# A change to a kernel

A Trainium2 kernel in raw Bass. Each change is traced through the code before it is run; then its result is given, and at the end why.

## The inputs

From the reference program:

~~~python
kernel_name = 'mk_recurrent_d1_jaxref_r4_e06a55'
~~~

The reference program's inputs, by name, type and shape:

~~~text
L0_attn_x: float32 [2, 2048, 256]
L0_attn_Wq: float32 [256, 256]
L0_attn_bq: float32 [256]
L0_attn_Wk: float32 [256, 256]
L0_attn_bk: float32 [256]
L0_attn_Wv: float32 [256, 256]
L0_attn_bv: float32 [256]
L0_attn_Wo: float32 [256, 256]
L0_attn_bo: float32 [256]
L0_attn_relative_k: float32 [511, 16]
L0_attn_relative_v: float32 [511, 16]
L0_ffn_in_proj_w: float32 [768, 256]
L0_ffn_in_proj_b: float32 [768]
L0_ffn_out_proj_w: float32 [256, 256]
L0_ffn_out_proj_b: float32 [256]
L0_ffn_ln1_g: float32 [256]
L0_ffn_ln1_b: float32 [256]
L0_ffn_ln2_g: float32 [256]
L0_ffn_ln2_b: float32 [256]
L0_ffn_wg: float32 [256, 8]
L0_ffn_w1: float32 [8, 256, 1024]
L0_ffn_b1: float32 [8, 1024]
L0_ffn_w2: float32 [8, 1024, 256]
L0_ffn_b2: float32 [8, 256]
~~~

## The kernel

This version passes the check below. Parts that the changes do not touch are left out, as marked.

~~~python
from contextlib import ExitStack
import concourse.bass as bass
from concourse import mybir
F32 = mybir.dt.float32
# ... lines 5 to 10 stand in the diff
AX_X = mybir.AxisListType.X
ds = bass.ds
P = 128
B, L, D = 2, 2048, 256
TOK = B * L
NT = TOK // P
H, DK = 16, 16
HH = H // 2
NC = B * 2
NI = L // P
W = HH * P
MAXLEN = 256
REL = 2 * MAXLEN - 1
EPS = 1e-5
FH, FHD = 4, 64
E, FF, CAP = 8, 1024, TOK // 8
# ... lines 27 to 34 stand in the diff
TSW = SPAN - 7
TVU = SPAN - P + 1
# ... lines 37 to 43 stand in the diff
START = 1
def start_counts(nc, sems):
    with nc.Block() as block:
        @block.sync
        def _(sp):
            for s in sems.values():
                sp.sem_inc(s, START)
def phase_project(nc, ins, dr, sem, sb, ps):
# ... lines 52 to 55 left out
    cst = sb("cst1", [P, C_N])
# ... lines 57 to 72 left out
    tp = ps("tp", [P, 2, CH * P])
# ... lines 74 to 77 left out
    S = {n: sem("a_" + n) for n in (
        "weights xload stats aggr eps std rstd normed kept tp_done xT proj qf p0 r1 p1 p2 hi lo cmm cf c0 cr1 c1 c2 vmm vout "
        "imm iout qstore0 qstore1 cstore vstore selc tabl tabl2").split()}
    start_counts(nc, S)
    with nc.Block() as block:
        @block.sync
        def _(sp):
# ... lines 85 to 90 left out
            for n, row in ((0, REL - 1), (1, 0)):
                src = bass.AP(ins["rk"].tensor, row * DK, [[1, DK], [0, HH], [1, 1]])
# ... lines 93 to 98 left out
            sp.dma_start(tk[:, mid + REL:SPAN],
                         bass.AP(rkT.tensor, REL - 1, [[REL, DK], [0, P], [1, 1]])).then_inc(S["tabl"], 16)
            tv, rv = dr["tv"], ins["rv"]
            sp.dma_start(tv[0:lo, :], bass.AP(rv.tensor, 0, [[0, lo], [1, DK]])).then_inc(S["tabl"], 16)
            sp.dma_start(tv[lo:mid, :], rv).then_inc(S["tabl"], 16)
            sp.dma_start(tv[mid:mid + REL, :], rv).then_inc(S["tabl"], 16)
            sp.dma_start(tv[mid + REL:SPAN, :],
                         bass.AP(rv.tensor, (REL - 1) * DK, [[0, P], [1, DK]])).then_inc(S["tabl"], 16)
            xv = ins["x"].rearrange("(c a p) n -> p c a n", a=CH, p=P)
            with sp.Fori(0, NCH // 2) as h:
                for u in range(2):
                    ch = h * 2 + u
                    sp.wait_ge(S["kept"], START + h * 2)
                    sp.dma_start(xc[:, u], xv[:, ds(ch, 1)].rearrange("p c a n -> p (c a) n")).then_inc(S["xload"], 16)
                    for n in range(4):
                        ready = ch * 4 + n + 1
# ... lines 115 to 122 stand in the diff
                                d = dr["qp"][ds(row, CH), q, :].rearrange("i (p l) -> p i l", l=P)
                                sp.dma_start(d, pair[:, n, q, :].rearrange("p (i l) -> p i l", l=P)).then_inc(S[f"qstore{n % 2}"], 16)
                            sp.wait_ge(S["c2"], START + ch * 2 + n + 1)
                            for q in range(PARTS):
                                for cl in range(2):
                                    d = dr["cs"][ds(row, CH), cl, q, :, :].rearrange("i h l -> h i l")
                                    sp.dma_start(d, cpart[cl * HH:(cl + 1) * HH, q, :].rearrange("h (i l) -> h i l", l=P)).then_inc(S["cstore"], 16)
                    sp.wait_ge(S["vout"], START + ch * CH + CH)
                    sp.dma_start(dr["v"].rearrange("(c a p) n -> p c a n", a=CH, p=P)[:, ds(ch, 1)].rearrange("p c a n -> p (c a) n"),
# ... lines 132 to 138 stand in the diff
        def _(dve):
            dve.wait_ge(S["weights"], START + 16 * 10)
            for n in range(2):
                nc.vector.tensor_scalar(selc[:, n, :], cst[:, C_HEAD:C_HEAD + HH], tc2[:, n:n + 1], None, ALU.mult).then_inc(S["selc"], 1)
            with dve.Fori(0, NCH // 2) as h:
                for u in range(2):
# ... lines 145 to 159 left out
                    for a in range(CH):
                        nc.vector.tensor_scalar(xnc[:, a, :], xc[:, u, a, :], mv[:, a, 0:1], rstd[:, a:a + 1],
                                                ALU.subtract, ALU.mult).then_inc(S["normed"], 1)
# ... lines 163 to 169 stand in the diff
                        else:
                            nc.vector.tensor_scalar(qf[:, n % 2, :], pq[:, n % 2, :], bqk[:, n:n + 1], DK ** -0.5,
                                                    ALU.add, ALU.mult).then_inc(S["qf"], 1)
                        dve.wait_ge(S["p0"], START + k + 1)
                        nc.vector.tensor_tensor(res[:], qf[:, n % 2, :], part[:, n % 2, 0, :], ALU.subtract).then_inc(S["r1"], 1)
                        if n < 2:
                            dve.wait_ge(S["hi"], START + ch * 2 + n + 1)
                            nc.vector.tensor_tensor(pair[:, n, 1, :], qf[:, n, :], pair[:, n, 0, :], ALU.subtract).then_inc(S["lo"], 1)
                        dve.wait_ge(S["p1"], START + k + 1)
                        nc.vector.tensor_tensor(part[:, n % 2, 2, :], res[:], part[:, n % 2, 1, :], ALU.subtract).then_inc(S["p2"], 1)
# ... lines 180 to 202 left out
        def _(act):
# ... lines 204 to 218 left out
        def _(pool):
# ... lines 220 to 223 left out
        def _(pe):
# ... lines 225 to 227 left out
            with pe.Fori(0, NCH) as ch:
                pe.wait_ge(S["normed"], START + ch * CH + CH)
                pe.wait_ge(S["xT"], START + ch * 2)
                for k in range(2):
                    for a in range(CH):
                        last = nc.tensor.transpose(tp[:, k, a * P:(a + 1) * P], xnc[:, a, k * P:(k + 1) * P], ident)
                last.then_inc(S["tp_done"], 1)
                pe.wait_ge(S["xT"], START + ch * 2 + 2)
                for n in range(4):
                    w, half = (wq, n) if n < 2 else (wk, n - 2)
                    pe.wait_ge(S["qf"], START + ch * 4 + (n - 1 if n > 1 else 0))
                    for k in range(2):
                        last = nc.tensor.matmul(pq[:, n % 2, :], w[:, k, half * P:(half + 1) * P], xT[:, k, :],
# ... lines 241 to 247 left out
                for a in range(CH):
                    pe.wait_ge(S["vout"], START + ch * CH + a)
                    for k in range(2):
                        last = nc.tensor.matmul(pv[:], xT[:, k, a * P:(a + 1) * P], wv[:, k, :], start=(k == 0), stop=(k == 1))
                    last.then_inc(S["vmm"], 1)
                    pe.wait_ge(S["iout"], START + ch * CH + a)
                    for c in range(2):
                        n = 512 if c == 0 else 256
                        for k in range(2):
                            last = nc.tensor.matmul(pi[:, c, 0:n], xT[:, k, a * P:(a + 1) * P], wi[:, k, c * 512:c * 512 + n],
                                                    start=(k == 0), stop=(k == 1))
                    last.then_inc(S["imm"], 1)
def phase_pairs(nc, ins, dr, sem, sb, ps):
# ... lines 261 to 263 left out
    cst = sb("cst2", [P, P])
# ... lines 265 to 269 left out
    pv_ = sb("pvp", [P, 2, 2, D])
# ... lines 271 to 278 left out
    tp = ps("tp2", [P, 2, 2, P])
# ... lines 280 to 282 left out
    S = {n: sem("b_" + n) for n in (
        "weights prod0 prod1 s0 s1 max diff exp sum rec prob vprod o tp oT proj z0 z1 stats aggr eps std rstd n0 n1 y1 kept "
        "ty y1T logit lout zset zeroed").split()}
# ... lines 286 to 325 left out
                    nc.vector.tensor_tensor(s[:, :, c, :], s[:, :, c, :], r[:], ALU.mult).then_inc(S["prob"], 1)
# ... lines 327 to 418 left out
    cst = sb("cst3", [P, C_N])
    mx, rec = sb("mx", [P, NT]), sb("rec", [P, NT])
# ... lines 421 to 423 left out
    loc, idx, keep, slot = sb("loc", [P, NT]), sb("idx", [P, NT]), sb("keep", [P, NT]), sb("slot", [P, NT])
# ... lines 425 to 495 left out
def phase_experts(nc, ins, dr, sem, sb, ps):
    CK = FF // P
    w1 = sb("w1e", [P, 2, CK, D])
    w2 = sb("w2e", [P, 2, CK, D])
    b1 = sb("b1e", [P, 2, CK])
    b2 = sb("b2e", [1, 2, D])
# ... lines 502 to 508 left out
    pw, pb, tp, py = ps("pw", [P, 2, 512]), ps("pb", [1, 512]), ps("tpe", [P, 2, CAP]), ps("pye", [P, 2, 512])
    S = {n: sem("d_" + n) for n in "load0 load1 const ones wmm bmm wout bout tp xT ymm yout stored".split()}
    with nc.Block() as block:
# ... lines 512 to 526 left out
        def _(pe):
            pe.wait_ge(S["const"], 16)
            pe.wait_ge(S["ones"], 1)
            for e in range(E):
# ... lines 531 to 543 left out
                for k in range(2):
                    for c in range(CK):
                        last = nc.tensor.matmul(pw[:, k, 0:D], w1[:, u, c, k * P:(k + 1) * P], w2[:, u, c, :],
# ... lines 547 to 559 left out
        def _(dve):
# ... lines 561 to 569 left out
        def _(act):
# ... lines 571 to 584 left out
def phase_gate(nc, ins, dr, sem, sb, ps):
    y1_all, gate, back_u = dr["y1_all"], dr["gate"], dr["back_u"]
    yg = sb("yg", [P, NT, D])
    g2, b2 = sb("g2", [P, D]), sb("b2ln", [P, D])
# ... lines 589 to 591 left out
    S = {n: sem("e_" + n) for n in "weights gathered z stats aggr eps std rstd n0 n1 n2 exp one rec out stored".split()}
    with nc.Block() as block:
        @block.sync
        def _(sp):
# ... lines 596 to 602 left out
        def _(pool):
# ... lines 604 to 607 left out
        def _(dve):
            dve.wait_ge(S["weights"], 32)
            dve.wait_ge(S["gathered"], 16 * NT)
            for h in range(NT // 4):
# ... lines 612 to 640 left out
                nc.vector.tensor_tensor(ez[:], z[:], ez[:], ALU.mult).then_inc(S["out"], 1)
        @block.scalar
        def _(act):
            for h in range(NT // 4):
# ... lines 645 to 647 left out
                if h:
                    act.wait_ge(S["stored"], 16 * h)
                nc.scalar.activation(ez[:], z[:], ACT.Exp, scale=-1.0).then_inc(S["exp"], 1)
def tile_at(i, k):
    if k >= 0:
        over = (i + k) // NI
        return (i + k) % NI, (2 * over if k < 3 else over + 1)
# ... lines 655 to 664 stand in the diff
    vrow = sb("vrow", [P, 4, HH * DK])
    vt = sb("vt", [P, 2, HH, 32])
# ... lines 667 to 672 stand in the diff
    cst = sb("cst6", [P, C_TRI])
    spp = ps("spp", [P, 2, 2, HH, 64])
# ... lines 675 to 703 stand in the diff
            for q in range(16):
# ... lines 705 to 760 stand in the diff
                                    start=True, stop=True)
        last.then_inc(S["mbp"], 1)
    def fold(pe, gg):
        pe.wait_ge(S["rom"], START + gg + 1)
        pe.wait_ge(S["pvs"], START + gg + 1)
        pe.wait_ge(S["normed"], START + gg)
        for h in range(HH):
            nc.tensor.matmul(otp[:, 0, :].rearrange("p (b l) -> p b l", b=16), cst[:, C_FOLD + 112 - 16 * h:C_FOLD + 240 - 16 * h],
                             rom[:, :, h, :], start=(h == 0), stop=False)
        for q in range(2):
            nc.tensor.matmul(otp[:, 0, :], cst[:, C_PICK + 64 - 64 * q:C_PICK + 192 - 64 * q], pvs[:, q, :],
                             start=False, stop=(q == 1))
        for q in range(2):
# ... lines 774 to 779 stand in the diff
        def _(sp):
            sp.dma_start(cst[:], ins["consts"][:, 0:C_TRI]).then_inc(S["tables"], 16)
# ... lines 782 to 997 stand in the diff
    x, g, y = sb("x6", [P, 2, CH, D]), sb("g6", [P, 2, CH, D]), sb("y6", [P, 2, CH, D])
    pp = ps("p6", [P, CH, 512])
    S = {n: sem("g_" + n) for n in "weights load0 load1 proj biased gated out store0 store1".split()}
    xv, gv, ov = (t.rearrange("(c a p) n -> p c a n", a=CH, p=P) for t in (ins["x"], dr["g"], ins["out"]))
    with nc.Block() as block:
        @block.sync
        def _(sp):
            sp.dma_start(wo[:], ins["woAT"].rearrange("(k p) n -> p k n", p=P)).then_inc(S["weights"], 16)
            sp.dma_start(bo[:], ins["boA"].partition_broadcast(P)).then_inc(S["weights"], 16)
            for ch in range(NCH):
# ... lines 1008 to 1017 left out
        def _(pe):
            pe.wait_ge(S["weights"], 32)
            for ch in range(NCH):
# ... lines 1021 to 1024 left out
                for a in range(CH):
                    for half in range(2):
                        last = nc.tensor.matmul(pp[:, a, 0:D], ot[:, u, half, a, :], wo[:, half, :], start=(half == 0), stop=(half == 1))
                last.then_inc(S["proj"], 1)
        @block.vector
        def _(dve):
# ... lines 1031 to 1042 left out
        def _(act):
            for ch in range(NCH):
                act.wait_ge(S["out"], ch + 1)
                act.dma_start(ov[:, ch], y[:, ch % 2]).then_inc(S[f"store{ch % 2}"], 16)
            for u in range(2):
                act.wait_ge(S[f"store{u}"], 16 * (NCH // 2))
def build(nc, ins):
    def dram(name, shape, dt=F32):
        return nc.dram_tensor(name, shape, dt, kind="Internal").ap()
    def scoped(ctx):
        def sb(name, shape, dt=F32):
            return ctx.enter_context(nc.sbuf_tensor(name, shape, dt))
        def ps(name, shape, dt=F32):
# ... lines 1056 to 1063 stand in the diff
        "tk": dram("key_table", [DK, SPAN]),
        "tv": dram("value_table", [SPAN, DK]),
        "disp": dram("dispatched", [TOK, D]),
        "yexp": dram("expert_rows", [TOK, D]),
        "g": dram("gate_rows", [TOK, D]),
        "ot": dram("attention_out", [NC * NI, P, P]),
    }
    with ExitStack() as whole:
        def sem(name):
            return whole.enter_context(nc.semaphore(name))
        with ExitStack() as gate_scope:
            sb, _ = scoped(gate_scope)
            dr["xn_all"] = dr["y1_all"] = sb("xn_all", [P, NT, D])
            dr["logits"] = sb("logits", [P, NT, E])
            dr["gate"] = sb("gate", [P, NT])
            dr["slot_u"], dr["back_u"] = sb("slot_u", [P, NT], U32), sb("back_u", [P, NT], U32)
            with ExitStack() as first:
                sb, _ = scoped(first)
# ... lines 1082 to 1092 left out
def kernel(**inputs):
# ... lines 1094 to 1099 left out
    def columns(b):
        return half_heads(b[None, :]).reshape(2, P).T
    consts = np.zeros((P, C_N), np.float32)
    p = np.arange(P)
    consts[p, C_ID + p] = 1
    consts[p, C_FOLD + 112 + p % 16] = 1
    for c in range(4):
        for d in range(DK):
            consts[32 * c + d, C_PICK + 64 + 16 * c + d] = 1
            consts[32 * c + DK, C_DEN + 64 + 16 * c + d] = 1
    consts[p, C_MASK + p // 16] = 1
    consts[p, C_MASKV + 7 - p // 16] = 1
    consts[:, C_TRI:C_TRI + P] = p[:, None] < p[None, :]
    consts[:, C_ONE:C_ONE + P] = 1
# ... lines 1114 to 1119 stand in the diff
        "wiT": a["L0_ffn_in_proj_w"].T, "woT": a["L0_ffn_out_proj_w"].T, "woAT": a["L0_attn_Wo"].T,
        "bqk": np.concatenate([columns(a["L0_attn_bq"]), columns(a["L0_attn_bk"])], 1),
        "bv": a["L0_attn_bv"], "bi": a["L0_ffn_in_proj_b"], "bo_f": a["L0_ffn_out_proj_b"], "boA": a["L0_attn_bo"],
        "rk": a["L0_attn_relative_k"], "rkT": a["L0_attn_relative_k"].T,
# ... lines 1124 to 1130 stand in the diff
    for name, v in host.items():
        arrays["in_" + name] = np.ascontiguousarray(v)
        ins[name] = nc.dram_tensor("in_" + name, v.shape, mybir.dt.from_np(v.dtype), kind="ExternalInput").ap()
    ins["out"] = nc.dram_tensor("out", (TOK, D), F32, kind="ExternalOutput").ap()
    build(nc, ins)
    r = run_bass_kernel_spmd(nc, [arrays], core_ids=[0])
    return r.results[0]["out"].reshape(B, L, D)
~~~

## The check

Each version is built for the chip and then run in the instruction-level simulator with its race detector on. The run must end, and the outputs must be finite and agree with the reference within bounds. A version can fail by a data race, a semaphore race, a deadlock, NaN or inf, wrong values, a read of memory that it has not written, or a refusal by the build. The simulator fills memory that was never written with NaN and refuses most reads of bytes that still belong to an earlier tile.

## Change 1, to the kernel above

~~~diff
--- before.py
+++ after.py
@@ -5,6 +5,7 @@
 BF16 = mybir.dt.bfloat16
 FP16 = mybir.dt.float16
 U32 = mybir.dt.uint32
+U16 = mybir.dt.uint16
 I32 = mybir.dt.int32
 ALU = mybir.AluOpType
 ACT = mybir.ActivationFunctionType
@@ -27,8 +28,12 @@
 CH = 4
 NCH = NT // CH
 BAND, HI, LO = 0, 1, 2
-KS = [0, 1, 2, -1, -2, -3, -4, -5, -6, 3, 4, 5, 6, 7, 8, 9]
-NB = 9
+USE = [0, 3, 1, 4, 2, 5, -1, 6, -2, 7, -3, 8, 9, -4, -5, -6]
+NX = 3
+LAST = USE[-NX:]
+SCORE = LAST + USE[:-NX]
+BANDS = [k for k in USE if k < 3]
+NB = len(BANDS)
 LOWEST = -6 * P - (P - 1)
 HIGHEST = 2 * P + (P - 1)
 SPAN = HIGHEST - LOWEST + 1
@@ -37,7 +42,9 @@
 TERMS = 6
 PARTS = 3
 QROWS = TERMS * DK
-ROWS = QROWS + PARTS
+ROWS = QROWS + 2 * PARTS
+K_PARTS = (0, 0, 0, 1, 1, 2)
+Q_PARTS = (0, 1, 2, 0, 1, 0)
 PAIRS = [(0, 0), (0, 1), (1, 0)]
 C_ID, C_FOLD, C_PICK, C_DEN, C_MASK, C_MASKV, C_TRI, C_ONE, C_HEAD, C_IOTA, C_CAPE = 0, 128, 368, 560, 752, 760, 768, 896, 1024, 1032, 1040
 C_N = 1048
@@ -115,8 +122,8 @@
                         sp.wait_ge(S["p2"], START + ready)
                         dst = dr["qs"] if n < 2 else dr["ks"]
                         row = (ch // 4) * (2 * NI) + (n % 2) * NI + (ch % 4) * CH
-                        for q in range(PARTS):
-                            d = dst[ds(row, CH), q * W * DK:(q + 1) * W * DK].rearrange("i (p l) -> p i l", l=P)
+                        for u6, q in enumerate(Q_PARTS if n < 2 else K_PARTS):
+                            d = dst[ds(row, CH), u6 * W * DK:(u6 + 1) * W * DK].rearrange("i (p l) -> p i l", l=P)
                             sp.dma_start(d, part[:, n % 2, q, :].rearrange("p (i l) -> p i l", l=P)).then_inc(S[f"qstore{n % 2}"], 16)
                         if n < 2:
                             for q in range(2):
@@ -132,7 +139,7 @@
                                  vs[:]).then_inc(S["vstore"], 16)
             sp.wait_ge(S["tabl"], START + 16 * 8)
             for n in range(2):
-                sp.wait_ge(S[f"qstore{n}"], START + 128 * NCH)
+                sp.wait_ge(S[f"qstore{n}"], START + 224 * NCH)
             sp.wait_ge(S["cstore"], START + 16 * 12 * NCH)
             sp.wait_ge(S["vstore"], START + 16 * NCH)
         @block.vector
@@ -163,7 +170,7 @@
                     for n in range(4):
                         k = ch * 4 + n
                         dve.wait_ge(S["proj"], START + k + 1)
-                        dve.wait_ge(S[f"qstore{n % 2}"], START + ch * 128 + (80 if n >= 2 else 0))
+                        dve.wait_ge(S[f"qstore{n % 2}"], START + ch * 224 + (128 if n >= 2 else 0))
                         dve.wait_ge(S["p2"], START + k)
                         if n < 2:
                             nc.vector.tensor_scalar(qf[:, n % 2, :], pq[:, n % 2, :], bqk[:, n:n + 1], None, ALU.add).then_inc(S["qf"], 1)
@@ -655,10 +662,10 @@
     inside = (i + k + NI) // NI
     return (i + k + NI) % NI, 1 - inside
 def phase_attend(nc, ins, dr, sem, sb, ps):
-    kst = sb("kst", [ROWS, NI, W], BF16)
-    slots = sb("slots", [P, NI, 2, HH, 64])
-    qst = sb("qst", [ROWS, 3, W], BF16)
-    qbd = sb("qbd", [P, 2, HH, P], FP16)
+    kt = sb("kt", [ROWS, 4, W], BF16)
+    slots = sb("slots", [P, NI + NX, 2, HH, 64])
+    qst = sb("qst", [ROWS, 2, W], BF16)
+    qbd = sb("qbd", [P, 2, 2, HH, P], FP16)
     tks = sb("tks", [P, 2, TSW], FP16)
     tvs = sb("tvs", [P, 2, TVU * DK], FP16)
     pp2 = sb("prob_parts", [P, 2, 2, 2, HH, 64], FP16)
@@ -667,6 +674,7 @@
     rc = sb("rc", [P, 3, DK])
     mx = sb("mxr", [P, 2, HH, 64])
     mb = sb("mb", [P, 2, HH, 64])
+    rom = sb("rom", [P, 16, HH, 8])
     mcol = sb("mcol", [P, 8])
     pvs = sb("pvs", [P, 2, P])
     otn = sb("otn", [P, P])
@@ -675,29 +683,36 @@
     ro = ps("ro", [P, 2, 8, HH, 8])
     pvp = ps("pvps", [P, 2, P])
     otp = ps("otp", [P, 2, P])
-    rom = mx[:].rearrange("p a h l -> p (a h l)").rearrange("p (b h l) -> p b h l", b=16, h=HH)
     mask = cst[:, C_MASK:C_MASK + 8]
     flat = slots[:].rearrange("p n a h l -> p (n a h l)")
     half_table = TVU * DK // 2
     tk_whole = flat[:, 0:TSW]
-    tv_whole = [flat[:, 2048:2048 + half_table]] * 2
+    tv_whole = flat[:, 2048:2048 + half_table]
+    NG = NC * NI
     S = {n: sem("f_" + n) for n in (
-        "tables preset kst q qbd_load qbd vrow0 vrow1 vrow2 vrow3 vt prob_hi prob_lo scored stored mxd turned mcol mbp mb sub prob used "
-        "split tables2 rom pvs folded rden normed otout").split()}
-    def scores(pe, gg, i, n, k, first):
-        if n == 0:
-            pe.wait_ge(S["q"], START + (gg + 1) * 16 * 4)
-            pe.wait_ge(S["qbd"], START + gg + 1)
-        if n < 2:
-            pe.wait_ge(S["mb"], START + gg)
+        "tables tables2 split preset k0 k1 k2 k3 q0 q1 qbd_load0 qbd_load1 qbd vrow0 vrow1 vrow2 vrow3 vt scored stored "
+        "mxd turned mcol mbp mb sub prob prob_hi prob_lo used rom pvs folded rden normed otout").split()}
+    def slot(g2, k):
+        if k in LAST:
+            return slots[:, LAST.index(k) * 2 + g2]
+        return slots[:, NX + USE.index(k)]
+    def used_before(gg, band):
+        return gg * NI + (USE.index(BANDS[band - 2]) + 1 if band >= 2 else 0)
+    def scores(pe, g, i, g2, m):
+        k = SCORE[m]
+        if m == 0:
+            pe.wait_ge(S[f"q{g2}"], START + (g // 2 + 1) * 48)
+            pe.wait_ge(S["qbd"], START + g + 1)
+        pe.wait_ge(S[f"k{m % 4}"], START + (g * 4 + m // 4 + 1) * 32)
+        if m < 2:
+            pe.wait_ge(S["mb"], START + g)
         else:
-            pe.wait_ge(S["stored"], START + gg * NI + n - 1)
-        j, cls = tile_at(i, k)
-        out = spp[:, n % 2]
+            pe.wait_ge(S["stored"], START + g * NI + m - 1)
+        out = spp[:, m % 2]
         def product(h):
             for half in range(2):
-                last = nc.tensor.matmul(out[:, half, h, :], kst[:, ds(j, 1), h * P:(h + 1) * P].rearrange("p a r -> p (a r)"),
-                                        qst[:, ds(cls, 1), h * P + half * 64:h * P + half * 64 + 64].rearrange("p a l -> p (a l)"),
+                last = nc.tensor.matmul(out[:, half, h, :], kt[:, m % 4, h * P:(h + 1) * P],
+                                        qst[:, g2, h * P + half * 64:h * P + half * 64 + 64],
                                         start=(h == 0), stop=(h == HH - 1), skip_group_check=True)
             return last
         def relative():
@@ -705,56 +720,52 @@
                 x0 = k * P - 8 * q - LOWEST - 7
                 for a, b in PAIRS:
                     nc.tensor.matmul(out[:, q // 8, :, (q % 8) * 8:(q % 8) * 8 + 8], tks[:, a, x0:x0 + P],
-                                     qbd[:, b, :, 8 * q:8 * q + 8], start=False, stop=False, skip_group_check=True)
+                                     qbd[:, g2, b, :, 8 * q:8 * q + 8], start=False, stop=False, skip_group_check=True)
         for h in range(HH - 1):
             product(h)
+        where_in_band(pe, i, k, relative)
+        product(HH - 1).then_inc(S["scored"], 1)
+    def where_in_band(pe, i, k, relative):
         if k == 0:
             relative()
-        elif -7 < k < 0:
-            with pe.If(i > -k - 1):
+        elif k in BANDS:
+            with pe.If(i > -k - 1 if k < 0 else i < NI - k):
                 relative()
-        elif k < 3:
-            with pe.If(i < NI - k):
-                relative()
-        product(HH - 1).then_inc(S["scored"], 1)
-    def values(pe, gg, i, n, k):
-        pe.wait_ge(S["prob"], START + gg * NI + n + 1)
-        pe.wait_ge(S["vt"], START + gg * NI + n + 1)
-        if n < NB:
-            pe.wait_ge(S["prob_lo"], START + gg * NB + n + 1)
-        if n == 0:
+    def values(pe, gg, i, g2, m):
+        k = USE[m]
+        pe.wait_ge(S["vt"], START + gg * NI + m + 1)
+        if k in BANDS:
+            pe.wait_ge(S["prob_lo"], START + gg * NB + BANDS.index(k) + 1)
+        else:
+            pe.wait_ge(S["prob"], START + gg * NI + m + 1)
+        if m == 0:
             pe.wait_ge(S["rom"], START + gg)
             pe.wait_ge(S["pvs"], START + gg)
         def relative():
+            parts = pp2[:, BANDS.index(k) % 2]
             for q in range(16):
                 u0 = k * P - 8 * q - 7 - LOWEST
                 for t, (a, b) in enumerate(PAIRS):
                     nc.tensor.matmul(ro[:, q // 8, q % 8, :, :], tvs[:, a, u0 * DK:(u0 + 8) * DK],
-                                     pp2[:, n % 2, b, q // 8, :, (q % 8) * 8:(q % 8) * 8 + 8],
-                                     start=(n == 0 and q % 8 == 0 and t == 0), stop=False, skip_group_check=True)
-        if k == 0:
-            relative()
-        elif -7 < k < 0:
-            with pe.If(i > -k - 1):
-                relative()
-        elif k < 3:
-            with pe.If(i < NI - k):
-                relative()
+                                     parts[:, b, q // 8, :, (q % 8) * 8:(q % 8) * 8 + 8],
+                                     start=(m == 0 and q % 8 == 0 and t == 0), stop=False, skip_group_check=True)
+        where_in_band(pe, i, k, relative)
         for h in range(HH):
             c, q = h % 4, h // 4
-            last = nc.tensor.matmul(pvp[32 * c:32 * c + 32, q, :].rearrange("p (a l) -> p a l", a=2), vt[:, n % 2, h, :],
-                                    slots[:, n, :, h, :], start=(n == 0 and q == 0), stop=(n == NI - 1),
+            last = nc.tensor.matmul(pvp[32 * c:32 * c + 32, q, :].rearrange("p (a l) -> p a l", a=2), vt[:, m % 2, h, :],
+                                    slot(g2, k)[:, :, h, :], start=(m == 0 and q == 0), stop=(m == NI - 1),
                                     skip_group_check=True)
         last.then_inc(S["used"], 1)
-    def turn_max(pe, gg):
-        pe.wait_ge(S["mxd"], START + (gg + 1) * NI)
-        pe.wait_ge(S["stored"], START + (gg + 1) * NI)
-        flat = mx[:].rearrange("p a h l -> p (a h l)")
+    def turn_max(pe, g):
+        pe.wait_ge(S["mxd"], START + (g + 1) * NI)
+        pe.wait_ge(S["stored"], START + (g + 1) * NI)
+        lanes = mx[:].rearrange("p a h l -> p (a h l)")
         tp = spp[:, 0].rearrange("p a h l -> p (a h l)")
         for c in range(8):
-            last = nc.tensor.transpose(tp[:, c * P:(c + 1) * P], flat[:, c * P:(c + 1) * P], cst[:, C_ID:C_ID + P])
+            last = nc.tensor.transpose(tp[:, c * P:(c + 1) * P], lanes[:, c * P:(c + 1) * P], cst[:, C_ID:C_ID + P])
         last.then_inc(S["turned"], 1)
-        pe.wait_ge(S["mcol"], START + gg + 1)
+    def spread_max(pe, g):
+        pe.wait_ge(S["mcol"], START + g + 1)
         bc = spp[:, 1].rearrange("p a h l -> p (a h l)")
         for c in range(8):
             last = nc.tensor.matmul(bc[:, c * P:(c + 1) * P], mcol[:, c:c + 1].to_broadcast([P, P]), cst[:, C_ID:C_ID + P],
@@ -774,6 +785,12 @@
             last = nc.tensor.matmul(otp[:, 1, :], cst[:, C_DEN + 64 - 64 * q:C_DEN + 192 - 64 * q], pvs[:, q, :],
                                     start=(q == 0), stop=(q == 1))
         last.then_inc(S["folded"], 1)
+    def over_groups(eng, body):
+        with eng.Fori(0, NG // 2 - 1) as t:
+            body(t * 2, 0, True)
+            body(t * 2 + 1, 1, True)
+        body(t * 0 + NG - 2, 0, True)
+        body(t * 0 + NG - 1, 1, False)
     start_counts(nc, S)
     with nc.Block() as block:
         @block.sync
@@ -782,216 +799,224 @@
             tk, tv = dr["tk"], dr["tv"]
             for l in range(8):
                 sp.dma_start(tk_whole[16 * l:16 * l + 16, :], tk[:, 7 - l:7 - l + TSW]).then_inc(S["tables"], 16)
-            sp.dma_start(tv_whole[0], bass.AP(tv.tensor, 0, [[DK, P], [1, TVU * DK // 2]])).then_inc(S["tables"], 16)
+            sp.dma_start(tv_whole, bass.AP(tv.tensor, 0, [[DK, P], [1, half_table]])).then_inc(S["tables"], 16)
             for n, row in ((1, REL - 1), (2, 0)):
-                src = bass.AP(ins["rv"].tensor, row * DK, [[0, P], [1, DK]])
-                sp.dma_start(rc[:, n, :], src).then_inc(S["tables"], 16)
+                sp.dma_start(rc[:, n, :], bass.AP(ins["rv"].tensor, row * DK, [[0, P], [1, DK]])).then_inc(S["tables"], 16)
             sp.wait_ge(S["split"], START + 4)
-            sp.dma_start(tv_whole[1], bass.AP(tv.tensor, TVU * DK // 2, [[DK, P], [1, TVU * DK // 2]])).then_inc(S["tables2"], 16)
-            def load_q(gg):
-                row = dr["qs"][ds(gg, 1), :]
-                at = 0
-                for parts in (3, 2, 1):
-                    rows = parts * DK
-                    src = row[:, 0:rows * W].rearrange("a (p n) -> p a n", n=W)
-                    sp.dma_start(qst[at:at + rows, :, :], src.to_broadcast([rows, 3, W])).then_inc(S["q"], 16)
-                    at += rows
-                sp.dma_start(qst[QROWS:ROWS, 1:3, :], dr["cs"][ds(gg, 1)].rearrange("a c q h l -> q (a c) (h l)")).then_inc(S["q"], 16)
+            sp.dma_start(tv_whole, bass.AP(tv.tensor, half_table, [[DK, P], [1, half_table]])).then_inc(S["tables2"], 16)
+            def load_q(g, g2):
+                row = dr["qs"][ds(g, 1), :].rearrange("a (p n) -> (a p) n", n=W)
+                sp.dma_start(qst[0:QROWS, g2, :], row).then_inc(S[f"q{g2}"], 16)
+                for cl in range(2):
+                    at = QROWS + cl * PARTS
+                    src = dr["cs"][ds(g, 1), cl].rearrange("a q h l -> (a q) (h l)")
+                    sp.dma_start(qst[at:at + PARTS, g2, :], src).then_inc(S[f"q{g2}"], 16)
                 for q in range(2):
-                    src = bass.AP(dr["qp"].tensor, (gg * 2 + q) * (DK * W), [[0, 8], [W, DK], [1, W]])
-                    sp.dma_start(qbd[:, q], src).then_inc(S["qbd_load"], 16)
-            def load_values(gg, i, c):
-                for n, k in enumerate(KS):
-                    j, _ = tile_at(i, k)
-                    if n < 4:
-                        sp.wait_ge(S["vt"], START + gg * NI)
-                    else:
-                        sp.wait_ge(S["vt"], START + gg * NI + n - 3)
-                    src = bass.AP(dr["v"].tensor, (c // 2) * (L * D) + (c % 2) * P + j * (P * D), [[D, P], [1, P]])
-                    sp.dma_start(vrow[:, n % 4, :], src).then_inc(S[f"vrow{n % 4}"], 16)
+                    src = bass.AP(dr["qp"].tensor, (g * 2 + q) * (DK * W), [[0, 8], [W, DK], [1, W]])
+                    sp.dma_start(qbd[:, g2, q], src).then_inc(S[f"qbd_load{g2}"], 16)
+            def load_key(g, i, m, scored):
+                j, cls = tile_at(i, SCORE[m])
+                if scored is not None:
+                    sp.wait_ge(S["scored"], scored)
+                row = dr["ks"][ds((g // NI) * NI + j, 1), :].rearrange("a (p n) -> (a p) n", n=W)
+                sp.dma_start(kt[0:QROWS, m % 4, :], row).then_inc(S[f"k{m % 4}"], 16)
+                src = ins["sel"][ds(cls, 1)].rearrange("a p n -> (a p) n")
+                sp.dma_start(kt[QROWS:ROWS, m % 4, :].bitcast(U16), src).then_inc(S[f"k{m % 4}"], 16)
+            def load_value(gg, i, m):
+                j, _ = tile_at(i, USE[m])
+                sp.wait_ge(S["vt"], START + gg * NI + max(m - 3, 0))
+                src = bass.AP(dr["v"].tensor, (gg // 32) * (L * D) + ((gg // NI) % 2) * P + j * (P * D), [[D, P], [1, P]])
+                sp.dma_start(vrow[:, m % 4, :], src).then_inc(S[f"vrow{m % 4}"], 16)
             def store(gg):
                 sp.wait_ge(S["normed"], START + gg + 1)
                 sp.dma_start(dr["ot"][ds(gg, 1)].rearrange("g p l -> p (g l)"), otn[:]).then_inc(S["otout"], 16)
-            with sp.Fori(0, NC) as c:
-                sp.wait_ge(S["scored"], START + c * (NI * NI))
-                sp.wait_ge(S["preset"], START + 4)
-                at = 0
-                for u, parts in enumerate((1, 1, 1, 2, 2, 3)):
-                    src = dr["ks"][ds(c * NI, NI), (parts - 1) * DK * W:parts * DK * W].rearrange("j (p n) -> p j n", n=W)
-                    sp.dma_start(kst[at:at + DK, :, :], src).then_inc(S["kst"], 16)
-                    at += DK
-                load_q(c * NI)
-                sp.wait_ge(S["scored"], START + c * (NI * NI) + NI)
-                load_q(c * NI + 1)
-                load_values(c * NI, c * 0, c)
-                with sp.Fori(1, NI - 1) as i:
-                    gg = c * NI + i
-                    sp.wait_ge(S["scored"], START + gg * NI + NI)
-                    load_q(gg + 1)
-                    store(gg - 1)
-                    load_values(gg, i, c)
-                store(c * NI + NI - 2)
-                load_values(c * NI + NI - 1, c * 0 + NI - 1, c)
-                store(c * NI + NI - 1)
-            sp.wait_ge(S["otout"], START + 16 * NC * NI)
+            load_q(0, 0)
+            for m in range(NI):
+                load_key(0, 0, m, START + m - 3 if m > 3 else None)
+            load_q(1, 1)
+            with sp.Fori(0, NG // 2 - 1) as t:
+                for u in range(2):
+                    gg = t * 2 + u
+                    sp.wait_ge(S["scored"], START + (gg + 1) * NI)
+                    for m in range(NI):
+                        load_value(gg, gg % NI, m)
+                        load_key(gg + 1, (gg + 1) % NI, m, START + (gg + 1) * NI + max(m - 3, 0))
+                        if m == 0:
+                            load_q(gg + 2, u)
+                    store(gg)
+            gg = t * 0 + NG - 2
+            for m in range(NI):
+                load_value(gg, gg % NI, m)
+                load_key(gg + 1, (gg + 1) % NI, m, START + (gg + 1) * NI + max(m - 3, 0))
+            store(gg)
+            for m in range(NI):
+                load_value(gg + 1, (gg + 1) % NI, m)
+            store(gg + 1)
+            sp.wait_ge(S["otout"], START + 16 * NG)
         @block.gpsimd
         def _(pool):
-            pool.wait_ge(S["preset"], START + 5)
+            pool.wait_ge(S["preset"], START + 3)
             pool.wait_ge(S["tables"], START + 16 * 12)
-            def diagonal(gg):
-                pool.wait_ge(S["qbd_load"], START + (gg + 1) * 32)
-                q = qbd[:].rearrange("p q h (b l) -> p (q h b) l", l=8)
+            def diagonal(g, g2):
+                pool.wait_ge(S[f"qbd_load{g2}"], START + (g // 2 + 1) * 32)
+                q = qbd[:, g2].rearrange("p q h (b l) -> p (q h b) l", l=8)
                 nc.gpsimd.tensor_tensor(q, q, mask.unsqueeze(1).to_broadcast([P, 2 * HH * 16, 8]), ALU.mult).then_inc(S["qbd"], 1)
-            def value_tiles(gg, i):
-                for n, k in enumerate(KS):
-                    j, cls = tile_at(i, k)
-                    pool.wait_ge(S["used"], START + gg * NI + (n - 1 if n else 0))
-                    pool.wait_ge(S[f"vrow{n % 4}"], START + (gg * 4 + n // 4 + 1) * 16)
-                    nc.gpsimd.tensor_tensor(vt[:, n % 2, :, 0:DK], vrow[:, n % 4, :].rearrange("p (h d) -> p h d", d=DK),
+            def body(gg, g2, more):
+                for m in range(NI):
+                    _, cls = tile_at(gg % NI, USE[m])
+                    pool.wait_ge(S[f"vrow{m % 4}"], START + (gg * 4 + m // 4 + 1) * 16)
+                    pool.wait_ge(S["used"], START + gg * NI + max(m - 1, 0))
+                    nc.gpsimd.tensor_tensor(vt[:, m % 2, :, 0:DK], vrow[:, m % 4, :].rearrange("p (h d) -> p h d", d=DK),
                                             rc[:, ds(cls, 1), :].to_broadcast([P, HH, DK]), ALU.add).then_inc(S["vt"], 1)
-            with pool.Fori(0, NC) as c:
-                diagonal(c * NI)
-                with pool.Fori(0, NI - 1) as i:
-                    diagonal(c * NI + i + 1)
-                    value_tiles(c * NI + i, i)
-                value_tiles(c * NI + NI - 1, NI - 1)
+                    if more and m == 7:
+                        diagonal(gg + 2, g2)
+            diagonal(0, 0)
+            diagonal(1, 1)
+            with pool.Fori(0, NG // 2 - 1) as t:
+                body(t * 2, 0, True)
+                body(t * 2 + 1, 1, True)
+            body(t * 0 + NG - 2, 0, False)
+            body(t * 0 + NG - 1, 1, False)
         @block.tensor
         def _(pe):
             pe.wait_ge(S["tables"], START + 16 * 12)
-            pe.wait_ge(S["preset"], START + 5)
+            pe.wait_ge(S["preset"], START + 3)
             pe.wait_ge(S["split"], START + 6)
-            with pe.Fori(0, NC) as c:
-                pe.wait_ge(S["kst"], START + c * 96 + 96)
-                for n, k in enumerate(KS):
-                    scores(pe, c * NI, c * 0, n, k, True)
-                turn_max(pe, c * NI)
-                with pe.Fori(0, NI - 1) as i:
-                    gg = c * NI + i
-                    for n, k in enumerate(KS):
-                        values(pe, gg, i, n, k)
-                        scores(pe, gg + 1, i + 1, n, k, False)
-                    turn_max(pe, gg + 1)
-                    fold(pe, gg)
-                for n, k in enumerate(KS):
-                    values(pe, c * NI + NI - 1, i * 0 + NI - 1, n, k)
-                fold(pe, c * NI + NI - 1)
+            def body(gg, g2, more):
+                i, g, j2 = gg % NI, gg + 1, 1 - g2
+                for m in range(NI - NX):
+                    values(pe, gg, i, g2, m)
+                    if more:
+                        scores(pe, g, g % NI, j2, m)
+                if more:
+                    for m in range(NI - NX, NI):
+                        scores(pe, g, g % NI, j2, m)
+                values(pe, gg, i, g2, NI - 3)
+                if more:
+                    turn_max(pe, g)
+                values(pe, gg, i, g2, NI - 2)
+                if more:
+                    spread_max(pe, g)
+                values(pe, gg, i, g2, NI - 1)
+                fold(pe, gg)
+            for m in range(NI):
+                scores(pe, 0, 0, 0, m)
+            turn_max(pe, 0)
+            spread_max(pe, 0)
+            over_groups(pe, body)
         @block.scalar
         def _(act):
-            def store_scores(gg, n, used):
-                act.wait_ge(S["scored"], START + gg * NI + n + 1)
+            def store_scores(g, g2, m, used):
+                act.wait_ge(S["scored"], START + g * NI + m + 1)
                 act.wait_ge(S["used"], START + used)
-                nc.scalar.activation(slots[:, n], spp[:, n % 2], ACT.Copy).then_inc(S["stored"], 1)
-            def exps(gg, n):
-                act.wait_ge(S["sub"], START + gg * NI + n + 1)
-                if n < NB:
-                    act.wait_ge(S["used"], START + gg * NI + max(n - 1, 0))
-                    nc.scalar.activation(pp2[:, n % 2, 0], slots[:, n], ACT.Exp).then_inc(S["prob_hi"], 1)
-                nc.scalar.activation(slots[:, n], slots[:, n], ACT.Exp).then_inc(S["prob"], 1)
-            def max_out(gg):
-                act.wait_ge(S["mbp"], START + gg + 1)
-                act.wait_ge(S["sub"], START + gg * NI)
+                nc.scalar.activation(slot(g2, SCORE[m]), spp[:, m % 2], ACT.Copy).then_inc(S["stored"], 1)
+            def exps(gg, g2, m):
+                k = USE[m]
+                act.wait_ge(S["sub"], START + gg * NI + m + 1)
+                if k in BANDS:
+                    band = BANDS.index(k)
+                    act.wait_ge(S["used"], START + used_before(gg, band))
+                    nc.scalar.activation(pp2[:, band % 2, 0], slot(g2, k), ACT.Exp).then_inc(S["prob_hi"], 1)
+                nc.scalar.activation(slot(g2, k), slot(g2, k), ACT.Exp).then_inc(S["prob"], 1)
+            def max_out(g):
+                act.wait_ge(S["mbp"], START + g + 1)
+                act.wait_ge(S["sub"], START + g * NI)
                 nc.scalar.activation(mb[:], spp[:, 1], ACT.Copy).then_inc(S["mb"], 1)
-            def values_out(gg):
+            def body(gg, g2, more):
+                exps(gg, g2, 0)
+                exps(gg, g2, 1)
+                for m in range(NI - NX):
+                    if more:
+                        k = SCORE[m]
+                        store_scores(gg + 1, 1 - g2, m, gg * NI + (0 if k in LAST else USE.index(k) + 1))
+                    exps(gg, g2, m + 2)
+                if more:
+                    for m in range(NI - NX, NI):
+                        store_scores(gg + 1, 1 - g2, m, gg * NI + USE.index(SCORE[m]) + 1)
+                exps(gg, g2, NI - 1)
+                if more:
+                    max_out(gg + 1)
                 act.wait_ge(S["used"], START + (gg + 1) * NI)
                 act.wait_ge(S["folded"], START + gg)
                 nc.scalar.activation(pvs[:], pvp[:], ACT.Copy).then_inc(S["pvs"], 1)
             act.wait_ge(S["split"], START + 6)
-            with act.Fori(0, NC) as c:
-                for n in range(NI):
-                    store_scores(c * NI, n, c * NI * NI)
-                max_out(c * NI)
-                with act.Fori(0, NI - 1) as i:
-                    gg = c * NI + i
-                    exps(gg, 0)
-                    exps(gg, 1)
-                    for n in range(NI):
-                        store_scores(gg + 1, n, gg * NI + n + 1)
-                        if n + 2 < NI:
-                            exps(gg, n + 2)
-                    max_out(gg + 1)
-                    values_out(gg)
-                for n in range(NI):
-                    exps(c * NI + NI - 1, n)
-                values_out(c * NI + NI - 1)
+            for m in range(NI):
+                store_scores(0, 0, m, 0)
+            max_out(0)
+            over_groups(act, body)
         @block.vector
         def _(dve):
-            def running_max(gg, n, folded=None):
-                dve.wait_ge(S["stored"], START + gg * NI + n + 1)
-                if n == 0:
-                    dve.wait_ge(S["folded"], START + folded)
-                    nc.vector.tensor_copy(mx[:], slots[:, 0]).then_inc(S["mxd"], 1)
+            def running_max(g, g2, m):
+                dve.wait_ge(S["stored"], START + g * NI + m + 1)
+                if m == 0:
+                    dve.wait_ge(S["turned"], START + g)
+                    nc.vector.tensor_copy(mx[:], slot(g2, SCORE[m])).then_inc(S["mxd"], 1)
                 else:
-                    dve.wait_ge(S["mxd"], START + gg * NI + n)
-                    nc.vector.tensor_tensor(mx[:], mx[:], slots[:, n], ALU.max).then_inc(S["mxd"], 1)
-            def subtract(gg, n):
-                if n == 0:
+                    dve.wait_ge(S["mxd"], START + g * NI + m)
+                    nc.vector.tensor_tensor(mx[:], mx[:], slot(g2, SCORE[m]), ALU.max).then_inc(S["mxd"], 1)
+            def subtract(gg, g2, m):
+                if m == 0:
                     dve.wait_ge(S["mb"], START + gg + 1)
-                nc.vector.tensor_tensor(slots[:, n], slots[:, n], mb[:], ALU.subtract).then_inc(S["sub"], 1)
-            def low_part(gg, n):
-                dve.wait_ge(S["prob"], START + gg * NI + n + 1)
-                dve.wait_ge(S["used"], START + gg * NI + max(n - 1, 0))
-                nc.vector.tensor_tensor(pp2[:, n % 2, 1], slots[:, n], pp2[:, n % 2, 0], ALU.subtract).then_inc(S["prob_lo"], 1)
-            def query_max(gg):
-                dve.wait_ge(S["turned"], START + gg + 1)
+                nc.vector.tensor_tensor(slot(g2, USE[m]), slot(g2, USE[m]), mb[:], ALU.subtract).then_inc(S["sub"], 1)
+            def low_part(gg, g2, m):
+                k = USE[m]
+                if k in BANDS:
+                    band = BANDS.index(k)
+                    dve.wait_ge(S["prob"], START + gg * NI + m + 1)
+                    dve.wait_ge(S["used"], START + used_before(gg, band))
+                    nc.vector.tensor_tensor(pp2[:, band % 2, 1], slot(g2, k), pp2[:, band % 2, 0],
+                                            ALU.subtract).then_inc(S["prob_lo"], 1)
+            def query_max(g):
+                dve.wait_ge(S["turned"], START + g + 1)
                 nc.vector.tensor_reduce(mcol[:], spp[:, 0].rearrange("p a h l -> p (a h l)").rearrange("p (c r) -> p c r", c=8),
                                         AX_X, ALU.max).then_inc(S["mcol"], 1)
-            def masked(gg):
+            def body(gg, g2, more):
+                g, j2 = gg + 1, 1 - g2
+                subtract(gg, g2, 0)
+                subtract(gg, g2, 1)
+                low_part(gg, g2, 0)
+                for m in range(NI - NX):
+                    subtract(gg, g2, m + 2)
+                    low_part(gg, g2, m + 1)
+                    if more:
+                        running_max(g, j2, m)
+                subtract(gg, g2, NI - 1)
+                if more:
+                    running_max(g, j2, NI - 3)
+                low_part(gg, g2, NI - 2)
+                if more:
+                    running_max(g, j2, NI - 2)
+                    running_max(g, j2, NI - 1)
+                    query_max(g)
+                low_part(gg, g2, NI - 1)
                 dve.wait_ge(S["used"], START + (gg + 1) * NI)
-                nc.vector.tensor_tensor(rom.rearrange("p b h l -> p (b h) l"), ro[:].rearrange("p a b h l -> p (a b h) l"),
-                                        mask_l.to_broadcast([P, P, 8]), ALU.mult).then_inc(S["rom"], 1)
-            def normalise(gg):
+                dve.wait_ge(S["folded"], START + gg)
+                nc.vector.tensor_tensor(rom[:].rearrange("p b h l -> p (b h) l"), ro[:].rearrange("p a b h l -> p (a b h) l"),
+                                        own.to_broadcast([P, P, 8]), ALU.mult).then_inc(S["rom"], 1)
                 dve.wait_ge(S["folded"], START + gg + 1)
                 dve.wait_ge(S["otout"], START + gg * 16)
                 nc.vector.reciprocal(otn[:], otp[:, 1, :]).then_inc(S["rden"], 1)
                 dve.wait_ge(S["rden"], START + gg + 1)
                 nc.vector.tensor_tensor(otn[:], otp[:, 0, :], otn[:], ALU.mult).then_inc(S["normed"], 1)
-            nc.vector.memset(kst[QROWS:ROWS, :, :], 1.0).then_inc(S["preset"], 1)
-            nc.vector.memset(qst[QROWS:ROWS, 0, :], 0.0).then_inc(S["preset"], 1)
             nc.vector.memset(rc[:, 0, :], 0.0).then_inc(S["preset"], 1)
             nc.vector.memset(vt[:], 0.0).then_inc(S["preset"], 1)
-            dve.wait_ge(S["preset"], START + 4)
+            dve.wait_ge(S["preset"], START + 2)
             nc.vector.memset(vt[:, :, :, DK:DK + 1], 1.0).then_inc(S["preset"], 1)
             dve.wait_ge(S["tables"], START + 16 * 12)
-            step = [START]
-            def split(dst, src):
-                for q, op in enumerate((None, ALU.subtract)):
-                    if op is None:
-                        ins_ = nc.vector.tensor_copy(dst[:, 0], src)
-                    else:
-                        ins_ = nc.vector.tensor_tensor(dst[:, 1], src, dst[:, 0], op)
-                    ins_.then_inc(S["split"], 1)
-                    step[0] += 1
-                    dve.wait_ge(S["split"], step[0])
-            split(tks[:], tk_whole)
-            split(tvs[:, :, 0:half_table], tv_whole[0])
-            dve.wait_ge(S["tables2"], START + 16)
-            split(tvs[:, :, half_table:], tv_whole[1])
-            mask_l = cst[:, C_MASKV:C_MASKV + 8].unsqueeze(1)
-            dve.wait_ge(S["tables"], START + 16 * 12)
-            with dve.Fori(0, NC) as c:
-                for n in range(NI):
-                    running_max(c * NI, n, c * NI)
-                query_max(c * NI)
-                with dve.Fori(0, NI - 1) as i:
-                    gg = c * NI + i
-                    subtract(gg, 0)
-                    subtract(gg, 1)
-                    low_part(gg, 0)
-                    for n in range(NI):
-                        if n + 2 < NI:
-                            subtract(gg, n + 2)
-                        if n + 1 < NB:
-                            low_part(gg, n + 1)
-                        running_max(gg + 1, n, gg)
-                    query_max(gg + 1)
-                    masked(gg)
-                    normalise(gg)
-                for n in range(NI):
-                    subtract(c * NI + NI - 1, n)
-                    if n < NB:
-                        low_part(c * NI + NI - 1, n)
-                masked(c * NI + NI - 1)
-                normalise(c * NI + NI - 1)
+            step = START
+            for dst, src in ((tks[:], tk_whole), (tvs[:, :, 0:half_table], tv_whole), (tvs[:, :, half_table:], tv_whole)):
+                if step == START + 4:
+                    dve.wait_ge(S["tables2"], START + 16)
+                nc.vector.tensor_copy(dst[:, 0], src).then_inc(S["split"], 1)
+                dve.wait_ge(S["split"], step + 1)
+                nc.vector.tensor_tensor(dst[:, 1], src, dst[:, 0], ALU.subtract).then_inc(S["split"], 1)
+                step += 2
+                dve.wait_ge(S["split"], step)
+            own = cst[:, C_MASKV:C_MASKV + 8].unsqueeze(1)
+            for m in range(NI):
+                running_max(0, 0, m)
+            query_max(0)
+            over_groups(dve, body)
 def phase_out(nc, ins, dr, sem, sb, ps):
     wo, bo = sb("woA", [P, 2, D]), sb("boA", [P, D])
     ot = sb("ot", [P, 2, 2, CH, P])
@@ -1056,8 +1081,8 @@
             return ctx.enter_context(nc.psum_tensor(name, shape, dt))
         return sb, ps
     dr = {
-        "qs": dram("q_parts", [NC * NI, PARTS * DK * W], BF16),
-        "ks": dram("k_parts", [NC * NI, PARTS * DK * W], BF16),
+        "qs": dram("q_parts", [NC * NI, TERMS * DK * W], BF16),
+        "ks": dram("k_parts", [NC * NI, TERMS * DK * W], BF16),
         "qp": dram("q_pair", [NC * NI, 2, DK * W], FP16),
         "cs": dram("class_constants", [NC * NI, 2, PARTS, HH, P], BF16),
         "v": dram("v_rows", [TOK, D]),
@@ -1114,6 +1139,8 @@
     consts[p, C_HEAD + p % HH] = 1
     consts[:, C_IOTA:C_IOTA + E] = E - np.arange(E)
     consts[:, C_CAPE:C_CAPE + E] = CAP * np.arange(E)
+    sel = np.zeros((3, 2 * PARTS, W), np.uint16)
+    sel[HI, :PARTS] = sel[LO, PARTS:] = 0x3F80
     host = {
         "x": a["L0_attn_x"].reshape(TOK, D),
         "wqT": half_heads(a["L0_attn_Wq"].T), "wkT": half_heads(a["L0_attn_Wk"].T), "wvT": a["L0_attn_Wv"].T,
@@ -1124,7 +1151,7 @@
         "rv": a["L0_attn_relative_v"],
         "g1": a["L0_ffn_ln1_g"], "b1ln": a["L0_ffn_ln1_b"], "g2": a["L0_ffn_ln2_g"], "b2ln": a["L0_ffn_ln2_b"],
         "wg": a["L0_ffn_wg"], "w1T": a["L0_ffn_w1"].transpose(0, 2, 1), "w2": a["L0_ffn_w2"],
-        "b1e": a["L0_ffn_b1"].reshape(E, FF // P, P).transpose(0, 2, 1), "b2e": a["L0_ffn_b2"], "consts": consts,
+        "b1e": a["L0_ffn_b1"].reshape(E, FF // P, P).transpose(0, 2, 1), "b2e": a["L0_ffn_b2"], "consts": consts, "sel": sel,
     }
     nc = bacc.Bacc("TRN2", target_bir_lowering=False, num_devices=1)
     arrays, ins = {}, {}
~~~

### Trace

1. Hunks in order.
- U16 alias.
- `KS` becomes `USE`, `NX`, `LAST`, `SCORE`, `BANDS`; `ROWS` goes from 99 to 102; `K_PARTS`/`Q_PARTS` added.
- phase_project stores six parts into `qs`/`ks`; end wait 224*NCH; DVE wait on `qstore`.
- phase_attend buffers: `kt` ring of 4, `slots` with NI+NX, `qst` and `qbd` double, `rom` its own.
- Semaphores renamed (`k0..k3`, `q0/q1`, `qbd_load0/1`); `scores`, `values` and `turn_max` rewritten; `slot`, `used_before`, `spread_max`, `over_groups` added.
- SP, Pool, PE, ACT and DVE streams rewritten over one flat group index.
- DRAM `qs`/`ks` widened to TERMS; host `sel` input added.

2. Constants. `USE` has 16 distinct values whose residues mod 16 are 0,3,1,4,2,5,15,6,14,7,13,8,9,12,11,10, so every tile is met once. `LAST` = [-4,-5,-6]; `SCORE` = [-4,-5,-6,0,3,1,4,2,5,-1,6,-2,7,-3,8,9]; `BANDS` has 9 entries.

3. phase_project counts. For n=0 there are 6 part stores and 2 pair stores, 8*16=128; for n=2 there are 6, 96; the sum is 224, matching `START + 224 * NCH`. The DVE wait `ch * 224 + (128 if n >= 2 else 0)` covers the stores of the earlier user of `part[:, n % 2]`. The ACT lines of that phase are left out; nothing is drawn from them.

4. Layout of terms. The removed code filled K rows from parts 0,0,0,1,1,2 and Q rows from 0..2, 0..1, 0. `K_PARTS` and `Q_PARTS` are the same lists. Each DRAM row is 6*16*1024 elements and is read as 96 rows of W. Rows 96..101: `qst` gets `cs` for cl=0 at 96..98 and cl=1 at 99..101. `sel[HI, :PARTS]` and `sel[LO, PARTS:]` hold 0x3F80, bf16 one, so the class choice moved from q to k with equal meaning. All bytes are written by DMA before the `q` and `k` waits.

5. Key ring. `load_key` issues two DMAs, 32 per use; PE waits `(g * 4 + m // 4 + 1) * 32`. For m=4 the DMA waits scored = START+g*16+1, so score 0 of that group has read `kt[:, 0]`. For m=0..3 it waits for all of group g-1. Closed, first and middle trips alike. `q{g2}`: three DMAs, 48; the reload of group gg+2 follows `scored >= START + (gg+1)*NI`, so the old readers are done.

6. Could SP's single queue hang? In group gg, `load_value(15)` needs vt count 12, which needs used 10 (values 0..9). PE does values 0..12 before scores 13..15, and key 15 follows value 15 on SP. Value 13 on PE comes after scores 15, whose keys need scored 12 of the group. Every wait points to earlier work. `store(gg)` waits for normed gg+1, which PE reaches through `fold` with no further load. Pool's `diagonal(gg + 2)` at m=7 waits for a load that SP issues at m=0. No cycle shows.

7. Setup. Presets count 3 and the waits of Pool and PE both ask for START+3. Tables: 1+8+1+2=12. The second `tv_whole` load waits for split START+4, which follows the first half's two operations. ACT waits for split START+6 before writing slots.

8. Space. `kst` 32 KiB becomes 8; slots grow 64 to 76; `qst` 6 to 4; `qbd` 4 to 8; `rom` adds 4. The net falls. PSUM tiles are unchanged.

9. Slot indices. The lines are:
`return slots[:, LAST.index(k) * 2 + g2]` and `return slots[:, NX + USE.index(k)]`.
The first gives -4 → 0 or 1, -5 → 2 or 3, -6 → 4 or 5. The second, with NX=3 and USE.index 0..12, gives 3..15. The allocation has NI+NX=19 entries, that is 6+13, yet 16..18 are never named. Do the ranges 0..5 and 3..15 meet within one group? For g2=0: k=-6 → 4 and k=3 (index 1) → 3+1=4. For g2=1: k=-5 → 3 and k=0 → 3; k=-6 → 5 and k=1 → 5. They do collide.

10. First trip, group 0, g2=0. ACT `store_scores(0, 0, m, 0)`: m=0 writes slot 0, m=1 slot 2, m=2 slot 4, m=3 slot 3, m=4 (k=3) slot 4 again. DVE `running_max(0, 0, 2)` reads slot 4 after `stored >= START + 3`. Is ACT's m=4 write held behind that read? ACT waits for `scored >= START + 5` and `used >= START + 0`. The fifth scored comes from PE, which waited for stored START+3, key loads, `q0`, `qbd` and, for m<2, mb. Key 4 waits scored START+1. None of those is incremented by `running_max`, whose semaphore is `mxd`. The first wait on `mxd` outside DVE is in `turn_max`, after all 16 scores. So the DVE read of slot 4 and the ACT rewrite have no order between them. The Trainium skill states that engines run in parallel with separate streams and order only through semaphores (the big picture page).

11. Consequences beyond ordering. The scores of k=-6 are replaced by those of k=3 in group 0; `subtract` then acts on slot 4 twice (USE index 1 and 15), and exp is applied to it twice. Even with luck in timing, the attention values would be wrong. Across groups there are more conflicts: `store_scores(gg+1, 1, 1, gg*NI)` for k=-5 writes slot 3 with only `used >= gg*NI`, while group gg's k=0 in slot 3 may still be under `subtract`, exp, `low_part` or PE's value product.

12. Other places. `scores(pe, 0, 0, 0, m)` passes a plain 0, so `pe.If` gets a Python bool; the printed lines do not say whether the builder takes it. That is a small possibility of a refusal. `rom` is now separate from `mx`, and its rewrite waits for `folded >= START + gg`, which closes it. `mx` of the next group waits for `turned`, also closed.

13. Weighing. The slot overlap is certain from the indices. It shows first as an unordered ACT write against a DVE read of slot 4 in the opening group, which the race detector meets long before outputs are compared; wrong values are the later face of the same fault. The forecast is a data race.

Verdict before the run: it fails with a data race (chance of passing: 3 in 100).

### Result

The version failed with a data race.

~~~text
RaceCondition: Single-core race (core 0)
WRITE(slots) without proper synchronization with prior op READ(slots) which is DVE instruction #1120, but this WRITE is only synchronized with DVE instructions through #1117.
Prior Instruction I-11411 : DVE TensorTensor wait:S[f_mxd]>=3 out=[dt.float32@mxr_set:[[1024, 128], [1, 1024]]] in=[dt.float32@mxr_set:[[1024, 128], [1, 1024]], dt.float32@slots_set+4096:[[19456, 128], [1, 1024]]] op=AluOpType.max  update:S[f_mxd]++1
Current Instruction I-10856 : ACT Activation wait:S[f_used]>=1 out=[dt.float32@slots_set+4096:[[19456, 128], [1, 1024]]] in=[dt.float32@spp_set:[[2048, 128], [1, 1024]], 0, 1, 0] func=ActivationFunctionType.Copy  update:S[f_stored]++1
~~~

## Trying a fix

Steps 9 and 10 found this: offset `slots_set+4096` is slot 4, read by the DVE max (`f_mxd` >= 3, `m` = 2) and written by the ACT copy (`f_used` >= 1). The shared slots must begin after all `2 * NX` doubled ones.

~~~diff
--- before.py
+++ after.py
@@ -696,5 +696,5 @@
         if k in LAST:
             return slots[:, LAST.index(k) * 2 + g2]
-        return slots[:, NX + USE.index(k)]
+        return slots[:, 2 * NX + USE.index(k)]
     def used_before(gg, band):
         return gg * NI + (USE.index(BANDS[band - 2]) + 1 if band >= 2 else 0)
~~~

The doubled tiles keep slots 0 to 5 and the other thirteen take 6 to 18, exactly filling `NI + NX` = 19. Rewrites then follow `used`: the whole group before last for doubled slots, the same tile of the last group for the rest. No space or count changes. The rings and the late `query_max` chain trace closed; what remains is a second fault hidden behind the first, such as the use of `t` after its loop or the plain Boolean given to `pe.If`. Chance of passing: 85 in 100.

The patched version passed the check.

The run confirms that entries 0 to 5 and 6 to 18 keep the two kinds of tile apart, and that neither `t` after its loop nor the plain bool given to `pe.If` stops the version; the patched version was not run on a chip. The patch cures the fault: no wait is added, and the doubling of `LAST` and the early scores stay. The printed lines show no other place to mend.

## Why change 1 failed

The waits around `slots` are counted for the entry's own tile, so they order its reuse only if no other live tile has that entry. The two formulas in `slot` break this: the single tiles start at entry 3, inside the doubled range 0 to 5. Before the change the scores of the tile at position `n` had entry `n`, one for each of the sixteen tiles. A chip would be harmed too: two tiles of one group go to the same bytes, so the scores of k = -6 are overwritten before `subtract`, whatever the timing of the reported pair.

The trace in hindsight. The forecast was right. Steps 9 and 10 decided it: the entry ranges, then the absence of any `mxd` wait before ACT's second write to entry 4. Step 10's "The first wait on `mxd` outside DVE is in `turn_max`" holds against the code. Step 11's second conflict, on `slots` entry 3 across groups, is false. ACT's store of k = -5 for group gg + 1 waits not only for `used` but also for `scored` >= `START + (gg + 1) * NI + 2`. PE gives that count only after `values` of group gg at m = 0, which itself waits for `prob_lo` of k = 0. So `subtract`, exp, `low_part` and the value product on entry 3 are all over by then. Step 11's general claim of conflicts across groups still holds, in the other direction: when gg is odd, its k = -5 stays in entry 3 until `values` at m = 14, while the store of k = 0 for group gg + 1 goes to the same entry after only the first `used` of group gg and a `scored` that PE gives right after `values` at m = 3. The forecast did not rest on it. Step 12's doubt whether `pe.If` accepts a plain bool is settled: the version built and ran. Step 6's search for a hang is borne out by the patched version, whose waits are the same. Step 3 rightly left the unprinted ACT lines of phase_project open.

To carry over. When a change maps buffer entries through two formulas, one for double-buffered items and one for single ones, list the entries that each formula gives over both parities, and check that no two items that are live at the same time share one. An entry that no index names is a warning, though not a fault by itself.
